# Per-tile bookkeeping for layer 2 of the CIN tower: how each group of four tiles divides between full-precision, Pool-split and Vector-split work, with the weight layout, preparation and matmul order that follow from it

A Trainium2 kernel in raw Bass, reviewed for correctness before it was run.

## The reference

~~~python
import numpy as np
import jax
import jax.numpy as jnp
def _softmax(x, axis=-1):
    return jax.nn.softmax(x, axis=axis)
def _gelu(x):
    return jax.nn.gelu(x, approximate=True)
def _silu(x):
    return jax.nn.silu(x)
def _sigmoid(x):
    return jax.nn.sigmoid(x)
def _layernorm(x, axis=-1, eps=1e-05):
    m = jnp.mean(x, axis=axis, keepdims=True)
    v = jnp.var(x, axis=axis, keepdims=True)
    return (x - m) / jnp.sqrt(v + eps)
def _scatter_add(tgt, idx, src, axis=0):
    return tgt.at[idx].add(src)
def _segment_sum(src, seg, n):
    return jax.ops.segment_sum(src, seg, n)
kernel_name = 'mk_dlrm_tower_d1_rec_r8_a84aa4'
def setup_inputs(seed: int=0):
    np.random.seed(seed)
    _w = jnp.asarray
    def _rec_inputs():
        import jax
        import jax.numpy as jnp
        _tk = jax.random.key(seed)
        dense_ctx = jax.random.normal(jax.random.fold_in(_tk, 190), (512, 16), jnp.float32)
        ids = jnp.stack([jax.random.randint(jax.random.fold_in(_tk, 200 + f), (512,), 0, v, jnp.int32) for f, v in enumerate([125000, 12500, 125000, 125000, 1000, 1250, 1000, 1000, 12500, 12500, 1250, 1000, 1250, 1000, 12500, 1250, 125000, 125000, 12500, 1250, 125000, 1000, 12500, 12500, 125000, 1000, 1250, 1250, 1250, 1000, 1000, 1000])], axis=1)
        tbl_0 = 0.05 * jax.random.normal(jax.random.fold_in(_tk, 500 + 0), (125000, 32), jnp.float32)
        tbl_1 = 0.05 * jax.random.normal(jax.random.fold_in(_tk, 500 + 1), (12500, 32), jnp.float32)
        tbl_2 = 0.05 * jax.random.normal(jax.random.fold_in(_tk, 500 + 2), (125000, 32), jnp.float32)
        tbl_3 = 0.05 * jax.random.normal(jax.random.fold_in(_tk, 500 + 3), (125000, 32), jnp.float32)
        tbl_4 = 0.05 * jax.random.normal(jax.random.fold_in(_tk, 500 + 4), (1000, 32), jnp.float32)
        tbl_5 = 0.05 * jax.random.normal(jax.random.fold_in(_tk, 500 + 5), (1250, 32), jnp.float32)
        tbl_6 = 0.05 * jax.random.normal(jax.random.fold_in(_tk, 500 + 6), (1000, 32), jnp.float32)
        tbl_7 = 0.05 * jax.random.normal(jax.random.fold_in(_tk, 500 + 7), (1000, 32), jnp.float32)
        tbl_8 = 0.05 * jax.random.normal(jax.random.fold_in(_tk, 500 + 8), (12500, 32), jnp.float32)
        tbl_9 = 0.05 * jax.random.normal(jax.random.fold_in(_tk, 500 + 9), (12500, 32), jnp.float32)
        tbl_10 = 0.05 * jax.random.normal(jax.random.fold_in(_tk, 500 + 10), (1250, 32), jnp.float32)
        tbl_11 = 0.05 * jax.random.normal(jax.random.fold_in(_tk, 500 + 11), (1000, 32), jnp.float32)
        tbl_12 = 0.05 * jax.random.normal(jax.random.fold_in(_tk, 500 + 12), (1250, 32), jnp.float32)
        tbl_13 = 0.05 * jax.random.normal(jax.random.fold_in(_tk, 500 + 13), (1000, 32), jnp.float32)
        tbl_14 = 0.05 * jax.random.normal(jax.random.fold_in(_tk, 500 + 14), (12500, 32), jnp.float32)
        tbl_15 = 0.05 * jax.random.normal(jax.random.fold_in(_tk, 500 + 15), (1250, 32), jnp.float32)
        tbl_16 = 0.05 * jax.random.normal(jax.random.fold_in(_tk, 500 + 16), (125000, 32), jnp.float32)
        tbl_17 = 0.05 * jax.random.normal(jax.random.fold_in(_tk, 500 + 17), (125000, 32), jnp.float32)
        tbl_18 = 0.05 * jax.random.normal(jax.random.fold_in(_tk, 500 + 18), (12500, 32), jnp.float32)
        tbl_19 = 0.05 * jax.random.normal(jax.random.fold_in(_tk, 500 + 19), (1250, 32), jnp.float32)
        tbl_20 = 0.05 * jax.random.normal(jax.random.fold_in(_tk, 500 + 20), (125000, 32), jnp.float32)
        tbl_21 = 0.05 * jax.random.normal(jax.random.fold_in(_tk, 500 + 21), (1000, 32), jnp.float32)
        tbl_22 = 0.05 * jax.random.normal(jax.random.fold_in(_tk, 500 + 22), (12500, 32), jnp.float32)
        tbl_23 = 0.05 * jax.random.normal(jax.random.fold_in(_tk, 500 + 23), (12500, 32), jnp.float32)
        tbl_24 = 0.05 * jax.random.normal(jax.random.fold_in(_tk, 500 + 24), (125000, 32), jnp.float32)
        tbl_25 = 0.05 * jax.random.normal(jax.random.fold_in(_tk, 500 + 25), (1000, 32), jnp.float32)
        tbl_26 = 0.05 * jax.random.normal(jax.random.fold_in(_tk, 500 + 26), (1250, 32), jnp.float32)
        tbl_27 = 0.05 * jax.random.normal(jax.random.fold_in(_tk, 500 + 27), (1250, 32), jnp.float32)
        tbl_28 = 0.05 * jax.random.normal(jax.random.fold_in(_tk, 500 + 28), (1250, 32), jnp.float32)
        tbl_29 = 0.05 * jax.random.normal(jax.random.fold_in(_tk, 500 + 29), (1000, 32), jnp.float32)
        tbl_30 = 0.05 * jax.random.normal(jax.random.fold_in(_tk, 500 + 30), (1000, 32), jnp.float32)
        tbl_31 = 0.05 * jax.random.normal(jax.random.fold_in(_tk, 500 + 31), (1000, 32), jnp.float32)
        _rk = jax.random.fold_in(_tk, 7)
        W_top1 = 0.0606339 * jax.random.normal(jax.random.fold_in(_tk, 801), (272, 512), jnp.float32)
        W_top2 = 0.0441942 * jax.random.normal(jax.random.fold_in(_tk, 802), (512, 256), jnp.float32)
        W_top3 = 0.0625 * jax.random.normal(jax.random.fold_in(_tk, 803), (256, 1), jnp.float32)
        b_top1 = jnp.zeros((512,), jnp.float32)
        b_top2 = jnp.zeros((256,), jnp.float32)
        return (dense_ctx, ids, tbl_0, tbl_1, tbl_2, tbl_3, tbl_4, tbl_5, tbl_6, tbl_7, tbl_8, tbl_9, tbl_10, tbl_11, tbl_12, tbl_13, tbl_14, tbl_15, tbl_16, tbl_17, tbl_18, tbl_19, tbl_20, tbl_21, tbl_22, tbl_23, tbl_24, tbl_25, tbl_26, tbl_27, tbl_28, tbl_29, tbl_30, tbl_31, W_top1, b_top1, W_top2, b_top2, W_top3)
    dense_ctx, ids, tbl_0, tbl_1, tbl_2, tbl_3, tbl_4, tbl_5, tbl_6, tbl_7, tbl_8, tbl_9, tbl_10, tbl_11, tbl_12, tbl_13, tbl_14, tbl_15, tbl_16, tbl_17, tbl_18, tbl_19, tbl_20, tbl_21, tbl_22, tbl_23, tbl_24, tbl_25, tbl_26, tbl_27, tbl_28, tbl_29, tbl_30, tbl_31, W_top1, b_top1, W_top2, b_top2, W_top3 = _rec_inputs()
    def _L0_rec_setup():
        import jax, jax.numpy as jnp
        import numpy as np
        B, F, D = (512, 32, 32)
        LAYER_SIZE = [128, 128]
        def _cin_forward(inputs, filters):
            x0 = inputs
            prev = inputs
            outs = []
            for W in filters:
                z = jnp.einsum('bhd,bmd->bhmd', x0, prev)
                b, h, m, d = z.shape
                z = z.reshape(b, h * m, d)
                cur = jnp.einsum('bpd,pn->bnd', z, W[0])
                cur = jax.nn.relu(cur)
                prev = cur
                outs.append(cur)
            result = jnp.concatenate(outs, axis=1)
            return jnp.sum(result, axis=-1)
        key = jax.random.key(seed)
        k1, k2, k3 = jax.random.split(key, 3)
        inputs = jax.random.normal(k1, (B, F, D), dtype=jnp.float32)
        field_nums = [F] + LAYER_SIZE
        filter_0 = jax.random.normal(k2, (1, field_nums[0] * field_nums[0], field_nums[1]), dtype=jnp.float32) * 0.05
        filter_1 = jax.random.normal(k3, (1, field_nums[0] * field_nums[1], field_nums[2]), dtype=jnp.float32) * 0.05
        return {'inputs': inputs, 'filter_0': filter_0, 'filter_1': filter_1}
    _L0_rec_all = _L0_rec_setup()
    _L0_rec_in = {k: v for k, v in _L0_rec_all.items() if k in ('filter_0', 'filter_1')}
    del _L0_rec_all
    return {'dense_ctx': dense_ctx, 'ids': ids, 'tbl_0': tbl_0, 'tbl_1': tbl_1, 'tbl_2': tbl_2, 'tbl_3': tbl_3, 'tbl_4': tbl_4, 'tbl_5': tbl_5, 'tbl_6': tbl_6, 'tbl_7': tbl_7, 'tbl_8': tbl_8, 'tbl_9': tbl_9, 'tbl_10': tbl_10, 'tbl_11': tbl_11, 'tbl_12': tbl_12, 'tbl_13': tbl_13, 'tbl_14': tbl_14, 'tbl_15': tbl_15, 'tbl_16': tbl_16, 'tbl_17': tbl_17, 'tbl_18': tbl_18, 'tbl_19': tbl_19, 'tbl_20': tbl_20, 'tbl_21': tbl_21, 'tbl_22': tbl_22, 'tbl_23': tbl_23, 'tbl_24': tbl_24, 'tbl_25': tbl_25, 'tbl_26': tbl_26, 'tbl_27': tbl_27, 'tbl_28': tbl_28, 'tbl_29': tbl_29, 'tbl_30': tbl_30, 'tbl_31': tbl_31, 'W_top1': W_top1, 'b_top1': b_top1, 'W_top2': W_top2, 'b_top2': b_top2, 'W_top3': W_top3, 'L0_rec_filter_0': _L0_rec_in['filter_0'], 'L0_rec_filter_1': _L0_rec_in['filter_1']}
def reference(dense_ctx, ids, tbl_0, tbl_1, tbl_2, tbl_3, tbl_4, tbl_5, tbl_6, tbl_7, tbl_8, tbl_9, tbl_10, tbl_11, tbl_12, tbl_13, tbl_14, tbl_15, tbl_16, tbl_17, tbl_18, tbl_19, tbl_20, tbl_21, tbl_22, tbl_23, tbl_24, tbl_25, tbl_26, tbl_27, tbl_28, tbl_29, tbl_30, tbl_31, W_top1, b_top1, W_top2, b_top2, W_top3, L0_rec_filter_0, L0_rec_filter_1):
    import jax
    import jax.numpy as jnp
    def _L0_rec_ref(inputs, filter_0, filter_1):
        import jax, jax.numpy as jnp
        import numpy as np
        B, F, D = (512, 32, 32)
        LAYER_SIZE = [128, 128]
        def _cin_forward(inputs, filters):
            x0 = inputs
            prev = inputs
            outs = []
            for W in filters:
                z = jnp.einsum('bhd,bmd->bhmd', x0, prev)
                b, h, m, d = z.shape
                z = z.reshape(b, h * m, d)
                cur = jnp.einsum('bpd,pn->bnd', z, W[0])
                cur = jax.nn.relu(cur)
                prev = cur
                outs.append(cur)
            result = jnp.concatenate(outs, axis=1)
            return jnp.sum(result, axis=-1)
        return _cin_forward(inputs, (filter_0, filter_1))
    e = jnp.stack([tbl_0[ids[:, 0]], tbl_1[ids[:, 1]], tbl_2[ids[:, 2]], tbl_3[ids[:, 3]], tbl_4[ids[:, 4]], tbl_5[ids[:, 5]], tbl_6[ids[:, 6]], tbl_7[ids[:, 7]], tbl_8[ids[:, 8]], tbl_9[ids[:, 9]], tbl_10[ids[:, 10]], tbl_11[ids[:, 11]], tbl_12[ids[:, 12]], tbl_13[ids[:, 13]], tbl_14[ids[:, 14]], tbl_15[ids[:, 15]], tbl_16[ids[:, 16]], tbl_17[ids[:, 17]], tbl_18[ids[:, 18]], tbl_19[ids[:, 19]], tbl_20[ids[:, 20]], tbl_21[ids[:, 21]], tbl_22[ids[:, 22]], tbl_23[ids[:, 23]], tbl_24[ids[:, 24]], tbl_25[ids[:, 25]], tbl_26[ids[:, 26]], tbl_27[ids[:, 27]], tbl_28[ids[:, 28]], tbl_29[ids[:, 29]], tbl_30[ids[:, 30]], tbl_31[ids[:, 31]]], axis=1)
    z = _L0_rec_ref(e, L0_rec_filter_0, L0_rec_filter_1)
    z = z.reshape(z.shape[0], -1)
    h = jnp.concatenate([z, dense_ctx], axis=1)
    h = jnp.maximum(h @ W_top1 + b_top1, 0.0)
    h = jnp.maximum(h @ W_top2 + b_top2, 0.0)
    y = h @ W_top3
    return y
_drawn_inputs = setup_inputs
def setup_inputs(seed=0):
    import zlib
    import numpy as np
    out = dict(_drawn_inputs(seed))
    spreads = {'b_top1': (0.0, 0.444), 'b_top2': (0.0, 0.428)}
    factors = {'tbl_0': 6.166,
     'tbl_1': 6.499,
     'tbl_2': 6.13,
     'tbl_3': 5.814,
     'tbl_4': 6.361,
     'tbl_5': 6.36,
     'tbl_6': 5.843,
     'tbl_7': 6.016,
     'tbl_8': 5.94,
     'tbl_9': 6.291,
     'tbl_10': 6.097,
     'tbl_11': 6.265,
     'tbl_12': 5.853,
     'tbl_13': 5.848,
     'tbl_14': 6.185,
     'tbl_15': 5.947,
     'tbl_16': 6.602,
     'tbl_17': 6.093,
     'tbl_18': 6.242,
     'tbl_19': 6.286,
     'tbl_20': 5.743,
     'tbl_21': 6.196,
     'tbl_22': 6.09,
     'tbl_23': 6.24,
     'tbl_24': 6.226,
     'tbl_25': 6.135,
     'tbl_26': 6.006,
     'tbl_27': 6.335,
     'tbl_28': 6.204,
     'tbl_29': 6.111,
     'tbl_30': 5.762,
     'tbl_31': 5.755,
     'L0_rec_filter_1': 8.0}
    for name, (base, spread) in spreads.items():
        noise = np.random.default_rng([zlib.crc32(name.encode()), seed]).standard_normal(out[name].shape)
        drawn = base * np.exp(spread * noise) if base else spread * noise
        out[name] = jnp.asarray(drawn.astype(out[name].dtype))
    for name, factor in factors.items():
        out[name] = (out[name] * factor).astype(out[name].dtype)
    return out
~~~

## The kernel before

This version passed the check below.

~~~python
from contextlib import ExitStack
import numpy as np
import concourse.bass as bass
from concourse import mybir
F32 = mybir.dt.float32
F32R = mybir.dt.float32r
I32 = mybir.dt.int32
ALU = mybir.AluOpType
ACT = mybir.ActivationFunctionType
AX = mybir.AxisListType
B, F, D = 512, 32, 32
N = 128
COLS = 512
CB = COLS // D
CHUNKS = B // CB
GATHERS = CB * F // 128
WRAP = F // 2
GROUPS = 8
SUB = 4
RING = 4
FULL, POOL, VEC = "F", "P", "V"
KIND = "FPPVPFPP"
SPLIT = [g for g in range(GROUPS) if KIND[g] != FULL]
WHOLE = [g for g in range(GROUPS) if KIND[g] == FULL]
BY_POOL = [g for g in range(GROUPS) if KIND[g] == POOL]
BY_VEC = [g for g in range(GROUPS) if KIND[g] == VEC]
H1, H2, DENSE = 512, 256, 16
EARLY = (CHUNKS - 2) * CB
def upto(kinds, g):
    return kinds.index(g) + 1
def build_cin_tower(nc, tables, ids, dense_t, w0_a, w0_b, w0_a16, w0_b16, w1, w_top1, b_top1,
                    w_top2, b_top2, w_top3, out):
    ctx = ExitStack()
    with ctx:
        def sb(name, shape, dt=F32):
            return ctx.enter_context(nc.sbuf_tensor(name, shape, dt))
        def ps(name, shape):
            return ctx.enter_context(nc.psum_tensor(name, shape, F32))
        def sem(name):
            return ctx.enter_context(nc.semaphore(name))
        x_dram = nc.dram_tensor("x_dram", [CHUNKS, F + WRAP, COLS], F32, kind="Internal").ap()
        ids_base = sb("ids_base", [128, 2, CHUNKS * GATHERS], I32)
        rows = sb("rows", [128, CHUNKS * GATHERS], I32)
        rows_now = sb("rows_now", [128, 2, GATHERS], I32)
        gathered = sb("gathered", [128, 2, GATHERS, D])
        A = sb("A", [128, GROUPS, COLS])
        R = sb("R", [128, 4, COLS])
        X = sb("X", [128, 2, COLS])
        Bm = sb("Bm", [128, 2, SUB, COLS])
        z1 = sb("z1", [128, 4, COLS])
        z16 = sb("z16", [128, COLS])
        z16_parts = sb("z16_parts", [128, COLS], F32R)
        v = sb("v", [128, COLS])
        z = sb("z", [128, RING, SUB * COLS])
        z_hi = sb("z_hi", [128, RING, SUB * COLS], F32R)
        z_lo = sb("z_lo", [128, RING, SUB * COLS], F32R)
        w0 = sb("w0", [128, 4, N])
        w016 = sb("w016", [128, N])
        w016_parts = sb("w016_parts", [128, N], F32R)
        w1_full = sb("w1_full", [128, max(len(WHOLE), 1), SUB * N])
        w1_hi = sb("w1_hi", [128, max(len(SPLIT), 1), SUB * N], F32R)
        w1_lo = sb("w1_lo", [128, max(len(SPLIT), 1), SUB * N], F32R)
        s1 = sb("s1", [128, B])
        s2 = sb("s2", [128, B])
        dense = sb("dense", [DENSE, B])
        wt1 = sb("wt1", [128, 2, H1])
        wt1_dense = sb("wt1_dense", [DENSE, H1])
        wt2 = sb("wt2", [128, H1 // 128, H2])
        wt3 = sb("wt3", [128, H2 // 128])
        bt1 = sb("bt1", [128, H1 // 128])
        bt2 = sb("bt2", [128, H2 // 128])
        y = sb("y", [1, B])
        w0_other = z[:, RING - 1, 0:4 * N].rearrange("p (t n) -> p t n", n=N)
        w016_other = z[:, RING - 1, 4 * N:5 * N]
        w1_raw = z[:, 0:2, :].rearrange("p r (g n) -> p (r g) n", n=SUB * N)
        h1 = R
        h2 = z1[:, 0:H2 // 128, :]
        A_ps = ps("A_ps", [128, 2, COLS])
        X_ps = ps("X_ps", [128, COLS])
        acc1 = ps("acc1", [128, COLS])
        acc2 = ps("acc2", [128, 2, COLS])
        top = ps("top", [128, 2, COLS])
        ids_in = sem("ids_in")
        w0_in = sem("w0_in")
        w1_in = sem("w1_in")
        tower_in = sem("tower_in")
        rows_ready = sem("rows_ready")
        rows_staged = sem("rows_staged")
        gather_done = [sem(f"gather_done{p}") for p in range(2)]
        x_written = sem("x_written")
        r_loaded = sem("r_loaded")
        a_loaded = [sem(f"a_loaded{h}") for h in range(2)]
        b_loaded = sem("b_loaded")
        w0_summed = sem("w0_summed")
        w016_hi_ready = sem("w016_hi_ready")
        w016_lo_ready = sem("w016_lo_ready")
        w1_hi_ready = sem("w1_hi_ready")
        w1_lo_ready = sem("w1_lo_ready")
        x_copied = sem("x_copied")
        a_copied = sem("a_copied")
        z1_ready = sem("z1_ready")
        z16_ready = sem("z16_ready")
        z16_hi_ready = sem("z16_hi_ready")
        z16_lo_ready = sem("z16_lo_ready")
        l1_done = sem("l1_done")
        u_ready = sem("u_ready")
        s1_ready = sem("s1_ready")
        z_ready = sem("z_ready")
        z_hi_ready = sem("z_hi_ready")
        z_lo_pool = sem("z_lo_pool")
        z_lo_vec = sem("z_lo_vec")
        mm_done = sem("mm_done")
        v_ready = sem("v_ready")
        s2_ready = sem("s2_ready")
        top_done = sem("top_done")
        h_ready = sem("h_ready")
        y_ready = sem("y_ready")
        out_written = sem("out_written")
        def wait_count(eng, s, count):
            if not (isinstance(count, int) and count <= 0):
                eng.wait_ge(s, count)
        def steps(eng, step):
            step(0, 0, 0)
            step(1, 0, 1)
            with eng.Fori(1, CHUNKS // 2 - 2) as i:
                for p in range(2):
                    step(2 * i + p, i, p)
            for c in range(CHUNKS - 4, CHUNKS):
                step(c, c // 2, c % 2)
        def exists(c, ahead):
            return not isinstance(c, int) or c + ahead < CHUNKS
        AT_X = {False: 1, True: 4}
        AT_L1 = {False: 1, True: 4}
        AT_U, AT_V, AT_S1, AT_S2 = 5, 1, 7, 3
        units = [(1, m) for m in range(H1 // 128)] + [(2, m) for m in range(H2 // 128)] + [(3, 0)]
        U = len(units)
        block = ctx.enter_context(nc.Block())
        @block.sync
        def _(sp):
            def write_x(n_half, q):
                sp.wait_ge(gather_done[q], 16 * GATHERS * (n_half + 1))
                n = 2 * n_half + q
                src = gathered[:, q, :, :].rearrange("p j d -> p (j d)")
                sp.dma_start(x_dram[n, 0:F, :].rearrange("f (s c) -> (f s) c", s=4), src)\
                    .then_inc(x_written, 16)
                sp.dma_start(x_dram[n, F:F + WRAP, :].rearrange("f (s c) -> (f s) c", s=4), src[0:4 * WRAP, :])\
                    .then_inc(x_written, 16)
            def load_r(n_half, q):
                n = 2 * n_half + q
                wait_count(sp, z1_ready, n)
                wait_count(sp, x_copied, n)
                sp.wait_ge(x_written, 32 * (n + 1))
                x = x_dram[n, :, :]
                for k in range(4):
                    rot = bass.AP(tensor=x.tensor, offset=x.offset + 4 * k * COLS, ap=[[COLS, F], [1, 4 * COLS]],
                                  runtime_checks=x.runtime_checks)
                    sp.dma_start(R[F * k:F * k + F, :, :].rearrange("p t c -> p (t c)"), rot).then_inc(r_loaded, 16)
                    two = bass.AP(tensor=x.tensor, offset=x.offset, ap=[[COLS, F], [WRAP * COLS, 2], [1, COLS]],
                                  runtime_checks=x.runtime_checks)
                    sp.dma_start(X[F * k:F * k + F, :, :], two).then_inc(r_loaded, 16)
            def load_a(n, half):
                for k in range(4):
                    g0 = half * GROUPS // 2
                    src = x_dram[n, 8 * k + g0:8 * k + g0 + GROUPS // 2, :].rearrange("f c -> (f c)")
                    sp.dma_start(A[32 * k:32 * k + 32, g0:g0 + GROUPS // 2, :].rearrange("p g c -> p (g c)"),
                                 src.partition_broadcast(32)).then_inc(a_loaded[half], 16)
            def load_b(p):
                for j in range(1, SUB):
                    cut = 128 - 32 * j
                    sp.dma_start(Bm[0:cut, p, j, :], Bm[32 * j:128, p, 0, :]).then_inc(b_loaded, 16)
                    sp.dma_start(Bm[cut:128, p, j, :], Bm[0:32 * j, p, 0, :]).then_inc(b_loaded, 16)
            sp.dma_start(ids_base[:, :, :], ids).then_inc(ids_in, 16)
            write_x(0, 0)
            load_r(0, 0)
            load_a(0, 0)
            sp.wait_ge(u_ready, 1)
            load_b(0)
            load_a(0, 1)
            write_x(0, 1)
            load_r(0, 1)
            for dst, src in ((wt1[:, :, :], w_top1[0:2 * N, :].rearrange("(k p) n -> p k n", p=128)),
                             (wt1_dense[:, :], w_top1[2 * N:2 * N + DENSE, :]),
                             (wt2[:, :, :], w_top2.rearrange("(k p) n -> p k n", p=128)),
                             (wt3[:, :], w_top3), (bt1[:, :], b_top1), (bt2[:, :], b_top2), (dense[:, :], dense_t)):
                sp.dma_start(dst, src).then_inc(tower_in, 16)
            def step(c, i, p):
                if exists(c, 2):
                    write_x(i + 1, p)
                    load_r(i + 1, p)
                if exists(c, 1):
                    sp.wait_ge(a_copied, GROUPS * c + GROUPS // 2)
                    load_a(c + 1, 0)
                    sp.wait_ge(u_ready, c + 2)
                    load_b(1 - p)
                    sp.wait_ge(a_copied, GROUPS * c + GROUPS)
                    load_a(c + 1, 1)
            steps(sp, step)
            sp.wait_ge(y_ready, 2)
            sp.dma_start(out.rearrange("b o -> o b"), y[:, :]).then_inc(out_written, 16)
            sp.wait_ge(out_written, 16)
        @block.gpsimd
        def _(pool):
            def stage_rows(n_half, q):
                n = 2 * n_half + q
                wait_count(pool, x_written, 32 * (n - 1))
                pool.tensor_copy(rows_now[:, q, :], rows[:, bass.ds(GATHERS * n, GATHERS)]).then_inc(rows_staged, 1)
                pool.wait_ge(rows_staged, n + 1)
            def gather(q, j):
                pool.indirect_dma_start(gathered[:, q, j, :], None, tables,
                                        bass.IndirectOffsetOnAxis(ap=rows_now[:, q, j:j + 1], axis=0))\
                    .then_inc(gather_done[q], 16)
            pool.wait_ge(ids_in, 16)
            pool.tensor_tensor(rows[:, :], ids_base[:, 0, :], ids_base[:, 1, :], ALU.add).then_inc(rows_ready, 1)
            pool.wait_ge(rows_ready, 1)
            for n_half, q in ((0, 0), (0, 1), (1, 0)):
                stage_rows(n_half, q)
                for j in range(GATHERS):
                    gather(q, j)
            def step(c, i, p):
                n_half, q = i + 1 + p, 1 - p
                if exists(c, 3):
                    stage_rows(n_half, q)
                for n in range(max(GATHERS, len(BY_POOL))):
                    if n < len(BY_POOL):
                        g = BY_POOL[n]
                        pool.wait_ge(z_hi_ready, len(SPLIT) * c + upto(SPLIT, g))
                        wait_count(pool, mm_done, GROUPS * c + g - RING + 1)
                        pool.tensor_tensor(z_lo[:, g % RING, :], z[:, g % RING, :], z_hi[:, g % RING, :].bitcast(F32),
                                           ALU.subtract).then_inc(z_lo_pool, 1)
                    if n < GATHERS and exists(c, 3):
                        gather(q, n)
            steps(pool, step)
        @block.scalar
        def _(act):
            def copy_x(c):
                act.wait_ge(r_loaded, 128 * (c + 1))
                wait_count(act, z1_ready, c)
                act.activation(X_ps[:, :], X[:, 0, :], ACT.Copy).then_inc(x_copied, 1)
            def round_z16(c):
                act.wait_ge(z16_ready, c + 1)
                wait_count(act, l1_done, c)
                act.activation(z16_parts[:, :], z16[:, :], ACT.Copy).then_inc(z16_hi_ready, 1)
            def relu_u(c, p):
                act.wait_ge(l1_done, c + 1)
                wait_count(act, z_ready, GROUPS * (c - 1))
                wait_count(act, s1_ready, c - 1)
                act.activation(Bm[:, p, 0, :], acc1[:, :], ACT.Relu).then_inc(u_ready, 1)
            def relu_v(c, p):
                act.wait_ge(mm_done, GROUPS * (c + 1))
                wait_count(act, s2_ready, c)
                act.activation(v[:, :], acc2[:, p, :], ACT.Relu).then_inc(v_ready, 1)
            def copy_a(c, g):
                act.wait_ge(a_loaded[g // (GROUPS // 2)], 64 * (c + 1))
                wait_count(act, z_ready, GROUPS * c + g - 1)
                act.activation(A_ps[:, g % 2, :], A[:, g, :], ACT.Copy).then_inc(a_copied, 1)
            def unit_out(n, b0, b1, count):
                layer, m = units[n]
                act.wait_ge(top_done, count)
                src = top[:, n % 2, 0:b1 - b0]
                if layer == 1:
                    act.activation(h1[:, m, b0:b1], src, ACT.Relu, bias=bt1[:, m:m + 1]).then_inc(h_ready, 1)
                elif layer == 2:
                    act.activation(h2[:, m, b0:b1], src, ACT.Relu, bias=bt2[:, m:m + 1]).then_inc(h_ready, 1)
                else:
                    act.activation(y[:, b0:b1], src[0:1, :], ACT.Copy).then_inc(y_ready, 1)
            act.dma_start(w0[:, :, :], w0_a).then_inc(w0_in, 16)
            act.dma_start(w016[:, :], w0_a16).then_inc(w0_in, 16)
            act.dma_start(w0_other, w0_b).then_inc(w0_in, 16)
            act.dma_start(w016_other, w0_b16).then_inc(w0_in, 16)
            act.dma_start(w1_raw[:, 0:len(SPLIT), :], w1[:, 0:len(SPLIT), :]).then_inc(w1_in, 16)
            act.dma_start(w1_full[:, :, :], w1[:, len(SPLIT):GROUPS, :]).then_inc(w1_in, 16)
            act.wait_ge(w0_summed, 1)
            act.activation(w016_parts[:, :], w016[:, :], ACT.Copy).then_inc(w016_hi_ready, 1)
            act.wait_ge(w1_in, 32)
            for n in range(len(SPLIT)):
                act.activation(w1_hi[:, n, :], w1_raw[:, n, :], ACT.Copy).then_inc(w1_hi_ready, 1)
            copy_x(0)
            round_z16(0)
            copy_a(0, 0)
            relu_u(0, 0)
            def step(c, i, p):
                first, last = isinstance(c, int) and c == 0, isinstance(c, int) and c == CHUNKS - 1
                for g in range(GROUPS):
                    if g == AT_X[first] - 1 and exists(c, 1):
                        copy_x(c + 1)
                    if g + 1 < GROUPS:
                        copy_a(c, g + 1)
                    elif exists(c, 1):
                        copy_a(c + 1, 0)
                    if g == AT_X[first] and exists(c, 1):
                        round_z16(c + 1)
                    if g in SPLIT:
                        act.wait_ge(z_ready, GROUPS * c + g + 1)
                        wait_count(act, mm_done, GROUPS * c + g - RING + 1)
                        act.activation(z_hi[:, g % RING, :], z[:, g % RING, :], ACT.Copy).then_inc(z_hi_ready, 1)
                    if g == AT_V and not first:
                        relu_v(c - 1, 1 - p)
                    if g == AT_U and exists(c, 1):
                        relu_u(c + 1, 1 - p)
                    if last and g == 0:
                        act.wait_ge(tower_in, 16 * 7)
                    if last and 1 <= g <= U:
                        unit_out(g - 1, 0, EARLY, g)
                if last:
                    for n in range(GROUPS - 1, U):
                        unit_out(n, 0, EARLY, n + 1)
            steps(act, step)
            relu_v(CHUNKS - 1, 1)
            for n in range(U):
                unit_out(n, EARLY, B, U + n + 1)
        @block.vector
        def _(dve):
            def layer1_products(c):
                dve.wait_ge(x_copied, c + 1)
                dve.wait_ge(r_loaded, 128 * (c + 1))
                wait_count(dve, z16_lo_ready, c)
                dve.tensor_tensor(z16[:, :], X_ps[:, :], X[:, 1, :], ALU.mult).then_inc(z16_ready, 1)
                wait_count(dve, l1_done, c)
                dve.tensor_tensor(z1[:, :, :], X_ps[:, :].unsqueeze(1).to_broadcast([128, 4, COLS]), R[:, :, :],
                                  ALU.mult).then_inc(z1_ready, 1)
                dve.wait_ge(z16_hi_ready, c + 1)
                dve.tensor_tensor(z16_parts[64:128, :], z16[64:128, :], z16_parts[64:128, :].bitcast(F32),
                                  ALU.subtract).then_inc(z16_lo_ready, 1)
            def sum_u(c, p):
                dve.wait_ge(u_ready, c + 1)
                dve.tensor_reduce(s1[:, bass.ds(CB * c, CB)], Bm[:, p, 0, :].rearrange("p (b d) -> p b d", d=D), AX.X, ALU.add)\
                    .then_inc(s1_ready, 1)
            def sum_v(c):
                dve.wait_ge(v_ready, c + 1)
                dve.tensor_reduce(s2[:, bass.ds(CB * c, CB)], v[:, :].rearrange("p (b d) -> p b d", d=D), AX.X, ALU.add)\
                    .then_inc(s2_ready, 1)
            def wait_slot_free(c, g):
                before, cc = (g - RING, c) if g >= RING else (g - RING + GROUPS, c - 1)
                if before in WHOLE:
                    wait_count(dve, mm_done, GROUPS * cc + before + 1)
                elif before in BY_POOL:
                    wait_count(dve, z_lo_pool, len(BY_POOL) * cc + upto(BY_POOL, before))
                else:
                    wait_count(dve, z_lo_vec, len(BY_VEC) * cc + upto(BY_VEC, before))
            def low_part(c, g):
                dve.wait_ge(z_hi_ready, len(SPLIT) * c + upto(SPLIT, g))
                wait_count(dve, mm_done, GROUPS * c + g - RING + 1)
                dve.tensor_tensor(z_lo[:, g % RING, :], z[:, g % RING, :], z_hi[:, g % RING, :].bitcast(F32),
                                  ALU.subtract).then_inc(z_lo_vec, 1)
            dve.wait_ge(w0_in, 64)
            dve.tensor_tensor(w016[:, :], w016[:, :], w016_other, ALU.add).then_inc(w0_summed, 1)
            dve.tensor_tensor(w0[:, 1:4, :], w0[:, 1:4, :], w0_other[:, 1:4, :], ALU.add).then_inc(w0_summed, 1)
            for k in range(1, 4):
                dve.tensor_tensor(w0[F * k:F * k + F, 0, :], w0[F * k:F * k + F, 0, :],
                                  w0_other[F * k:F * k + F, 0, :], ALU.add).then_inc(w0_summed, 1)
            dve.wait_ge(w016_hi_ready, 1)
            for k in (1, 3):
                dve.tensor_tensor(w016_parts[F * k:F * k + F, :], w016[F * k:F * k + F, :],
                                  w016_parts[F * k:F * k + F, :].bitcast(F32), ALU.subtract).then_inc(w016_lo_ready, 1)
            dve.wait_ge(w1_hi_ready, len(SPLIT))
            for n in range(len(SPLIT)):
                dve.tensor_tensor(w1_lo[:, n, :], w1_raw[:, n, :], w1_hi[:, n, :].bitcast(F32), ALU.subtract)\
                    .then_inc(w1_lo_ready, 1)
            layer1_products(0)
            dve.wait_ge(w1_lo_ready, len(SPLIT))
            dve.wait_ge(w0_summed, 5)
            def step(c, i, p):
                first = isinstance(c, int) and c == 0
                for g in range(GROUPS):
                    if g == AT_X[first] and exists(c, 1):
                        layer1_products(c + 1)
                    if g == 0:
                        dve.wait_ge(b_loaded, 96 * (c + 1))
                    dve.wait_ge(a_copied, GROUPS * c + g + 1)
                    wait_slot_free(c, g)
                    dve.tensor_tensor(z[:, g % RING, :].rearrange("p (j c) -> p j c", c=COLS),
                                      A_ps[:, g % 2, :].unsqueeze(1).to_broadcast([128, SUB, COLS]),
                                      Bm[:, p, :, :], ALU.mult).then_inc(z_ready, 1)
                    if g - 1 in BY_VEC:
                        low_part(c, g - 1)
                    if first and g == 0:
                        sum_u(0, 0)
                    if g == AT_S2 and not first:
                        sum_v(c - 1)
                    if g == AT_S1 and exists(c, 1):
                        sum_u(c + 1, 1 - p)
                if GROUPS - 1 in BY_VEC:
                    low_part(c, GROUPS - 1)
            steps(dve, step)
            sum_v(CHUNKS - 1)
        @block.tensor
        def _(pe):
            def layer1(c):
                pe.wait_ge(z1_ready, c + 1)
                wait_count(pe, u_ready, c)
                for t in range(4):
                    pe.matmul(acc1[:, :], w0[:, t, :], z1[:, t, :], start=(t == 0), stop=False)
                pe.wait_ge(z16_lo_ready, c + 1)
                pe.matmul(acc1[:, :], w016_parts[:, :], z16_parts[:, :], start=False, stop=True).then_inc(l1_done, 1)
            def group(c, g, p):
                acc = acc2[:, p, :]
                last = g == GROUPS - 1
                if g in WHOLE:
                    pe.wait_ge(z_ready, GROUPS * c + g + 1)
                    w, n = w1_full, WHOLE.index(g)
                    for j in range(SUB):
                        mm = pe.matmul(acc, w[:, n, N * j:N * j + N], z[:, g % RING, COLS * j:COLS * j + COLS],
                                       start=(g == 0 and j == 0), stop=(last and j == SUB - 1))
                    mm.then_inc(mm_done, 1)
                    return
                n = SPLIT.index(g)
                pe.wait_ge(z_hi_ready, len(SPLIT) * c + n + 1)
                for j in range(SUB):
                    for w in (w1_hi, w1_lo):
                        pe.matmul(acc, w[:, n, N * j:N * j + N], z_hi[:, g % RING, COLS * j:COLS * j + COLS],
                                  start=(g == 0 and j == 0 and w is w1_hi), stop=False)
                if g in BY_POOL:
                    pe.wait_ge(z_lo_pool, len(BY_POOL) * c + upto(BY_POOL, g))
                else:
                    pe.wait_ge(z_lo_vec, len(BY_VEC) * c + upto(BY_VEC, g))
                for j in range(SUB):
                    mm = pe.matmul(acc, w1_hi[:, n, N * j:N * j + N], z_lo[:, g % RING, COLS * j:COLS * j + COLS],
                                   start=False, stop=(last and j == SUB - 1))
                mm.then_inc(mm_done, 1)
            def unit(n, b0, b1, h_before):
                layer, m = units[n]
                M = 1 if layer == 3 else 128
                dst = top[0:M, n % 2, 0:b1 - b0]
                if layer == 1:
                    wait_count(pe, h_ready, h_before + n - 1)
                    terms = [(wt1[:, 0, 128 * m:128 * m + 128], s1[:, b0:b1]), (wt1[:, 1, 128 * m:128 * m + 128], s2[:, b0:b1]),
                             (wt1_dense[:, 128 * m:128 * m + 128], dense[:, b0:b1])]
                elif layer == 2:
                    pe.wait_ge(h_ready, h_before + (H1 // 128 if m == 0 else n - 1))
                    terms = [(wt2[:, k, 128 * m:128 * m + 128], h1[:, k, b0:b1]) for k in range(H1 // 128)]
                else:
                    pe.wait_ge(h_ready, h_before + n)
                    terms = [(wt3[:, k:k + 1], h2[:, k, b0:b1]) for k in range(H2 // 128)]
                for k, (w, rhs) in enumerate(terms):
                    mm = pe.matmul(dst, w, rhs, start=(k == 0), stop=(k == len(terms) - 1))
                mm.then_inc(top_done, 1)
            pe.wait_ge(w0_summed, 5)
            pe.wait_ge(w016_lo_ready, 2)
            layer1(0)
            pe.wait_ge(w1_in, 32)
            wait_count(pe, w1_lo_ready, len(SPLIT))
            def step(c, i, p):
                wait_count(pe, v_ready, c - 1)
                first, last = isinstance(c, int) and c == 0, isinstance(c, int) and c == CHUNKS - 1
                if last:
                    pe.wait_ge(tower_in, 16 * 7)
                    pe.wait_ge(s2_ready, CHUNKS - 2)
                    pe.wait_ge(s1_ready, CHUNKS)
                for g in range(GROUPS):
                    group(c, g, p)
                    if g == AT_L1[first] and exists(c, 1):
                        layer1(c + 1)
                    if last and g < U:
                        unit(g, 0, EARLY, 0)
            steps(pe, step)
            pe.wait_ge(s2_ready, CHUNKS)
            pe.wait_ge(y_ready, 1)
            for n in range(U):
                unit(n, EARLY, B, U - 1)
_TABLES = [f"tbl_{f}" for f in range(F)]
def kernel(**inputs):
    import concourse.bacc as bacc
    from concourse.bass_utils import run_bass_kernel_spmd
    tables = np.concatenate([np.asarray(inputs[t]) for t in _TABLES], axis=0)
    sizes = [np.asarray(inputs[t]).shape[0] for t in _TABLES]
    starts = np.array([sum(sizes[:f]) for f in range(F)], np.int32)
    ids = np.asarray(inputs["ids"]).T.reshape(F, CHUNKS, 4, GATHERS).transpose(0, 2, 1, 3).reshape(128, -1)
    row_base = np.broadcast_to(starts[:, None, None], (F, 4, CHUNKS * GATHERS)).reshape(128, -1).astype(ids.dtype)
    w0 = np.asarray(inputs["L0_rec_filter_0"])[0].reshape(F, F, N)
    h = np.arange(F)
    first = np.tile(h[None, :, None], (4, 1, 4))
    other = (first + 4 * np.arange(4)[:, None, None] + np.arange(4)) % F
    half = np.arange(WRAP)
    pad = lambda a: np.tile(np.concatenate([a, np.zeros_like(a)]), (4, 1))
    w1 = np.asarray(inputs["L0_rec_filter_1"])[0].reshape(4, GROUPS, 4, 32, N)
    q, r, g, j = np.ogrid[0:4, 0:32, 0:GROUPS, 0:SUB]
    w1 = w1[q, g, (q + j) % 4, r].reshape(128, GROUPS, SUB * N)[:, SPLIT + WHOLE]
    columns = lambda a, n: np.asarray(a).reshape(n, 128).T
    arrays = {
        "tables": tables,
        "ids": np.stack([ids, row_base], axis=1),
        "dense_t": np.asarray(inputs["dense_ctx"]).T,
        "w0_a": w0[first, other].reshape(128, 4, N),
        "w0_b": w0[other, first].reshape(128, 4, N),
        "w0_a16": pad(w0[half, half + WRAP]),
        "w0_b16": pad(w0[half + WRAP, half]),
        "w1": w1,
        "w_top1": np.asarray(inputs["W_top1"]),
        "b_top1": columns(inputs["b_top1"], H1 // 128),
        "w_top2": np.asarray(inputs["W_top2"]),
        "b_top2": columns(inputs["b_top2"], H2 // 128),
        "w_top3": columns(inputs["W_top3"], H2 // 128),
    }
    arrays = {name: np.ascontiguousarray(a) for name, a in arrays.items()}
    nc = bacc.Bacc("TRN2", target_bir_lowering=False, num_devices=1)
    args = {name: nc.dram_tensor(name, a.shape, mybir.dt.from_np(a.dtype), kind="ExternalInput").ap()
            for name, a in arrays.items()}
    out = nc.dram_tensor("out", (B, 1), F32, kind="ExternalOutput").ap()
    build_cin_tower(nc, **args, out=out)
    return run_bass_kernel_spmd(nc, [arrays], core_ids=[0]).results[0]["out"]
~~~

## The change

The change describes the layer-2 work tile by tile, so that one group may mix full fp32 tiles with tiles whose low part comes from Pool or from Vector. `CUTS`, `TILES_SPLIT` and `TILES_WHOLE` then drive the host-side weight order, the widths of the high and low copies and the matmul sequence. The three weight tensors are indexed by tile, and the high and low weight parts are each made by one wide instruction in place of six. The table in `KIND` keeps the previous assignment of whole groups, so it serves as the baseline for mixed ones.

~~~diff
--- before.py
+++ after.py
@@ -17,14 +17,16 @@
 WRAP = F // 2
 GROUPS = 8
 SUB = 4
 RING = 4
-FULL, POOL, VEC = "F", "P", "V"
-KIND = "FPPVPFPP"
-SPLIT = [g for g in range(GROUPS) if KIND[g] != FULL]
-WHOLE = [g for g in range(GROUPS) if KIND[g] == FULL]
-BY_POOL = [g for g in range(GROUPS) if KIND[g] == POOL]
-BY_VEC = [g for g in range(GROUPS) if KIND[g] == VEC]
+KIND = "FFFF PPPP PPPP VVVV PPPP FFFF PPPP PPPP".split()
+CUTS = [(k.count("P"), k.count("P") + k.count("V")) for k in KIND]
+BY_POOL = [g for g in range(GROUPS) if "P" in KIND[g]]
+BY_VEC = [g for g in range(GROUPS) if "V" in KIND[g]]
+SPLIT = [g for g in range(GROUPS) if CUTS[g][1]]
+WHOLE = [g for g in range(GROUPS) if "F" in KIND[g]]
+TILES_SPLIT = [(g, j) for g in range(GROUPS) for j in range(CUTS[g][1])]
+TILES_WHOLE = [(g, j) for g in range(GROUPS) for j in range(CUTS[g][1], SUB)]
 H1, H2, DENSE = 512, 256, 16
 EARLY = (CHUNKS - 2) * CB
 def upto(kinds, g):
     return kinds.index(g) + 1
@@ -56,11 +58,11 @@
         z_lo = sb("z_lo", [128, RING, SUB * COLS], F32R)
         w0 = sb("w0", [128, 4, N])
         w016 = sb("w016", [128, N])
         w016_parts = sb("w016_parts", [128, N], F32R)
-        w1_full = sb("w1_full", [128, max(len(WHOLE), 1), SUB * N])
-        w1_hi = sb("w1_hi", [128, max(len(SPLIT), 1), SUB * N], F32R)
-        w1_lo = sb("w1_lo", [128, max(len(SPLIT), 1), SUB * N], F32R)
+        w1_full = sb("w1_full", [128, len(TILES_WHOLE), N])
+        w1_hi = sb("w1_hi", [128, len(TILES_SPLIT), N], F32R)
+        w1_lo = sb("w1_lo", [128, len(TILES_SPLIT), N], F32R)
         s1 = sb("s1", [128, B])
         s2 = sb("s2", [128, B])
         dense = sb("dense", [DENSE, B])
         wt1 = sb("wt1", [128, 2, H1])
@@ -71,9 +73,9 @@
         bt2 = sb("bt2", [128, H2 // 128])
         y = sb("y", [1, B])
         w0_other = z[:, RING - 1, 0:4 * N].rearrange("p (t n) -> p t n", n=N)
         w016_other = z[:, RING - 1, 4 * N:5 * N]
-        w1_raw = z[:, 0:2, :].rearrange("p r (g n) -> p (r g) n", n=SUB * N)
+        w1_raw = z[:, 0:2, :].rearrange("p r (t n) -> p (r t) n", n=N)
         h1 = R
         h2 = z1[:, 0:H2 // 128, :]
         A_ps = ps("A_ps", [128, 2, COLS])
         X_ps = ps("X_ps", [128, COLS])
@@ -224,10 +226,11 @@
                     if n < len(BY_POOL):
                         g = BY_POOL[n]
                         pool.wait_ge(z_hi_ready, len(SPLIT) * c + upto(SPLIT, g))
                         wait_count(pool, mm_done, GROUPS * c + g - RING + 1)
-                        pool.tensor_tensor(z_lo[:, g % RING, :], z[:, g % RING, :], z_hi[:, g % RING, :].bitcast(F32),
-                                           ALU.subtract).then_inc(z_lo_pool, 1)
+                        part = slice(0, COLS * CUTS[g][0])
+                        pool.tensor_tensor(z_lo[:, g % RING, part], z[:, g % RING, part],
+                                           z_hi[:, g % RING, part].bitcast(F32), ALU.subtract).then_inc(z_lo_pool, 1)
                     if n < GATHERS and exists(c, 3):
                         gather(q, n)
             steps(pool, step)
         @block.scalar
@@ -266,15 +269,14 @@
             act.dma_start(w0[:, :, :], w0_a).then_inc(w0_in, 16)
             act.dma_start(w016[:, :], w0_a16).then_inc(w0_in, 16)
             act.dma_start(w0_other, w0_b).then_inc(w0_in, 16)
             act.dma_start(w016_other, w0_b16).then_inc(w0_in, 16)
-            act.dma_start(w1_raw[:, 0:len(SPLIT), :], w1[:, 0:len(SPLIT), :]).then_inc(w1_in, 16)
-            act.dma_start(w1_full[:, :, :], w1[:, len(SPLIT):GROUPS, :]).then_inc(w1_in, 16)
+            act.dma_start(w1_raw[:, 0:len(TILES_SPLIT), :], w1[:, 0:len(TILES_SPLIT), :]).then_inc(w1_in, 16)
+            act.dma_start(w1_full[:, :, :], w1[:, len(TILES_SPLIT):, :]).then_inc(w1_in, 16)
             act.wait_ge(w0_summed, 1)
             act.activation(w016_parts[:, :], w016[:, :], ACT.Copy).then_inc(w016_hi_ready, 1)
             act.wait_ge(w1_in, 32)
-            for n in range(len(SPLIT)):
-                act.activation(w1_hi[:, n, :], w1_raw[:, n, :], ACT.Copy).then_inc(w1_hi_ready, 1)
+            act.activation(w1_hi[:, :, :], w1_raw[:, 0:len(TILES_SPLIT), :], ACT.Copy).then_inc(w1_hi_ready, 1)
             copy_x(0)
             round_z16(0)
             copy_a(0, 0)
             relu_u(0, 0)
@@ -291,9 +293,10 @@
                         round_z16(c + 1)
                     if g in SPLIT:
                         act.wait_ge(z_ready, GROUPS * c + g + 1)
                         wait_count(act, mm_done, GROUPS * c + g - RING + 1)
-                        act.activation(z_hi[:, g % RING, :], z[:, g % RING, :], ACT.Copy).then_inc(z_hi_ready, 1)
+                        part = slice(0, COLS * CUTS[g][1])
+                        act.activation(z_hi[:, g % RING, part], z[:, g % RING, part], ACT.Copy).then_inc(z_hi_ready, 1)
                     if g == AT_V and not first:
                         relu_v(c - 1, 1 - p)
                     if g == AT_U and exists(c, 1):
                         relu_u(c + 1, 1 - p)
@@ -332,16 +335,18 @@
             def wait_slot_free(c, g):
                 before, cc = (g - RING, c) if g >= RING else (g - RING + GROUPS, c - 1)
                 if before in WHOLE:
                     wait_count(dve, mm_done, GROUPS * cc + before + 1)
-                elif before in BY_POOL:
+                    return
+                if before in BY_POOL:
                     wait_count(dve, z_lo_pool, len(BY_POOL) * cc + upto(BY_POOL, before))
-                else:
+                if before in BY_VEC:
                     wait_count(dve, z_lo_vec, len(BY_VEC) * cc + upto(BY_VEC, before))
             def low_part(c, g):
                 dve.wait_ge(z_hi_ready, len(SPLIT) * c + upto(SPLIT, g))
                 wait_count(dve, mm_done, GROUPS * c + g - RING + 1)
-                dve.tensor_tensor(z_lo[:, g % RING, :], z[:, g % RING, :], z_hi[:, g % RING, :].bitcast(F32),
+                part = slice(COLS * CUTS[g][0], COLS * CUTS[g][1])
+                dve.tensor_tensor(z_lo[:, g % RING, part], z[:, g % RING, part], z_hi[:, g % RING, part].bitcast(F32),
                                   ALU.subtract).then_inc(z_lo_vec, 1)
             dve.wait_ge(w0_in, 64)
             dve.tensor_tensor(w016[:, :], w016[:, :], w016_other, ALU.add).then_inc(w0_summed, 1)
             dve.tensor_tensor(w0[:, 1:4, :], w0[:, 1:4, :], w0_other[:, 1:4, :], ALU.add).then_inc(w0_summed, 1)
@@ -351,14 +356,13 @@
             dve.wait_ge(w016_hi_ready, 1)
             for k in (1, 3):
                 dve.tensor_tensor(w016_parts[F * k:F * k + F, :], w016[F * k:F * k + F, :],
                                   w016_parts[F * k:F * k + F, :].bitcast(F32), ALU.subtract).then_inc(w016_lo_ready, 1)
-            dve.wait_ge(w1_hi_ready, len(SPLIT))
-            for n in range(len(SPLIT)):
-                dve.tensor_tensor(w1_lo[:, n, :], w1_raw[:, n, :], w1_hi[:, n, :].bitcast(F32), ALU.subtract)\
-                    .then_inc(w1_lo_ready, 1)
+            dve.wait_ge(w1_hi_ready, 1)
+            dve.tensor_tensor(w1_lo[:, :, :], w1_raw[:, 0:len(TILES_SPLIT), :], w1_hi[:, :, :].bitcast(F32),
+                              ALU.subtract).then_inc(w1_lo_ready, 1)
             layer1_products(0)
-            dve.wait_ge(w1_lo_ready, len(SPLIT))
+            dve.wait_ge(w1_lo_ready, 1)
             dve.wait_ge(w0_summed, 5)
             def step(c, i, p):
                 first = isinstance(c, int) and c == 0
                 for g in range(GROUPS):
@@ -391,32 +395,33 @@
                 for t in range(4):
                     pe.matmul(acc1[:, :], w0[:, t, :], z1[:, t, :], start=(t == 0), stop=False)
                 pe.wait_ge(z16_lo_ready, c + 1)
                 pe.matmul(acc1[:, :], w016_parts[:, :], z16_parts[:, :], start=False, stop=True).then_inc(l1_done, 1)
+            OPENS = (w1_full, z, CUTS[0][1]) if CUTS[0][1] < SUB else (w1_hi, z_hi, 0)
+            CLOSES = (w1_full, z, SUB - 1) if not CUTS[-1][1] else \
+                     (w1_hi, z_lo, CUTS[-1][0] - 1 if CUTS[-1][0] else CUTS[-1][1] - 1)
             def group(c, g, p):
                 acc = acc2[:, p, :]
-                last = g == GROUPS - 1
+                def tile(w, kept, zz, j):
+                    return pe.matmul(acc, w[:, kept.index((g, j)), :], zz[:, g % RING, COLS * j:COLS * j + COLS],
+                                     start=(g == 0 and (w, zz, j) == OPENS), stop=(g == GROUPS - 1 and (w, zz, j) == CLOSES))
                 if g in WHOLE:
                     pe.wait_ge(z_ready, GROUPS * c + g + 1)
-                    w, n = w1_full, WHOLE.index(g)
-                    for j in range(SUB):
-                        mm = pe.matmul(acc, w[:, n, N * j:N * j + N], z[:, g % RING, COLS * j:COLS * j + COLS],
-                                       start=(g == 0 and j == 0), stop=(last and j == SUB - 1))
-                    mm.then_inc(mm_done, 1)
-                    return
-                n = SPLIT.index(g)
-                pe.wait_ge(z_hi_ready, len(SPLIT) * c + n + 1)
-                for j in range(SUB):
-                    for w in (w1_hi, w1_lo):
-                        pe.matmul(acc, w[:, n, N * j:N * j + N], z_hi[:, g % RING, COLS * j:COLS * j + COLS],
-                                  start=(g == 0 and j == 0 and w is w1_hi), stop=False)
-                if g in BY_POOL:
-                    pe.wait_ge(z_lo_pool, len(BY_POOL) * c + upto(BY_POOL, g))
-                else:
-                    pe.wait_ge(z_lo_vec, len(BY_VEC) * c + upto(BY_VEC, g))
-                for j in range(SUB):
-                    mm = pe.matmul(acc, w1_hi[:, n, N * j:N * j + N], z_lo[:, g % RING, COLS * j:COLS * j + COLS],
-                                   start=False, stop=(last and j == SUB - 1))
+                    for j in range(CUTS[g][1], SUB):
+                        mm = tile(w1_full, TILES_WHOLE, z, j)
+                if g in SPLIT:
+                    pe.wait_ge(z_hi_ready, len(SPLIT) * c + upto(SPLIT, g))
+                    for j in range(CUTS[g][1]):
+                        tile(w1_hi, TILES_SPLIT, z_hi, j)
+                        tile(w1_lo, TILES_SPLIT, z_hi, j)
+                    if g in BY_VEC:
+                        pe.wait_ge(z_lo_vec, len(BY_VEC) * c + upto(BY_VEC, g))
+                        for j in range(*CUTS[g]):
+                            mm = tile(w1_hi, TILES_SPLIT, z_lo, j)
+                    if g in BY_POOL:
+                        pe.wait_ge(z_lo_pool, len(BY_POOL) * c + upto(BY_POOL, g))
+                        for j in range(CUTS[g][0]):
+                            mm = tile(w1_hi, TILES_SPLIT, z_lo, j)
                 mm.then_inc(mm_done, 1)
             def unit(n, b0, b1, h_before):
                 layer, m = units[n]
                 M = 1 if layer == 3 else 128
@@ -437,9 +442,9 @@
             pe.wait_ge(w0_summed, 5)
             pe.wait_ge(w016_lo_ready, 2)
             layer1(0)
             pe.wait_ge(w1_in, 32)
-            wait_count(pe, w1_lo_ready, len(SPLIT))
+            pe.wait_ge(w1_lo_ready, 1)
             def step(c, i, p):
                 wait_count(pe, v_ready, c - 1)
                 first, last = isinstance(c, int) and c == 0, isinstance(c, int) and c == CHUNKS - 1
                 if last:
@@ -473,9 +478,9 @@
     half = np.arange(WRAP)
     pad = lambda a: np.tile(np.concatenate([a, np.zeros_like(a)]), (4, 1))
     w1 = np.asarray(inputs["L0_rec_filter_1"])[0].reshape(4, GROUPS, 4, 32, N)
     q, r, g, j = np.ogrid[0:4, 0:32, 0:GROUPS, 0:SUB]
-    w1 = w1[q, g, (q + j) % 4, r].reshape(128, GROUPS, SUB * N)[:, SPLIT + WHOLE]
+    w1 = w1[q, g, (q + j) % 4, r].reshape(128, GROUPS * SUB, N)[:, [SUB * g + j for g, j in TILES_SPLIT + TILES_WHOLE]]
     columns = lambda a, n: np.asarray(a).reshape(n, 128).T
     arrays = {
         "tables": tables,
         "ids": np.stack([ids, row_base], axis=1),
~~~

## The check

The check is the build for the chip, then a run in the instruction-level simulator with its race detector on. The run must end, and the outputs must be finite and agree with the reference within bounds. The ways it can end:

A. it passes
B. a data race: two accesses to the same memory (SBUF, PSUM or DRAM) that nothing orders, a PSUM bank conflict among them
C. a semaphore race: a wait that different increments can meet, or an increment or clear that is not ordered with a wait and can change what the wait sees
D. deadlock or hang: instructions wait on each other for ever, whether the build finds the cycle, the simulator stops, or the run times out
E. NaN or inf turns up in an output or on the way
F. wrong values: finite, but they differ from the reference by more than the check allows
G. a read of memory that was never written or still holds another tile's data, or an access out of bounds
H. the build refuses the kernel: no space, an operand or instruction that the hardware rules do not allow, or a check of the builder such as low-precision accumulation
I. the chip stops the program with an error

## The review, before the run

**What the tables evaluate to.** `CUTS` is (0,0), (4,4), (4,4), (0,4), (4,4), (0,0), (4,4), (4,4). `BY_POOL` is [1,2,4,6,7], `BY_VEC` is [3], `SPLIT` has the same six groups as before and `WHOLE` is [0,5]. `TILES_SPLIT` has 24 entries and `TILES_WHOLE` has 8. No group is mixed, so the mixed paths are never taken.

**Weight staging in the ring.** `w1_raw` aliases `z` slots 0 and 1 as 2·16 = 32 tiles, of which 24 are used. The merge `p (r t) n` is regular, because 16·128 = 2048 is the slot stride. `w0_other` and `w016_other` are in slot 3 and do not overlap it.
- ACT reads `w1_raw` after `act.wait_ge(w1_in, 32)`.
- DVE reads it after `dve.wait_ge(w1_hi_ready, 1)`, and the single wide activation makes that one increment.
- The first `z` write follows `dve.wait_ge(w1_lo_ready, 1)`, which covers DVE's own reads and, through `w1_hi_ready`, ACT's.
- PE waits `w1_in` for `w1_full`. It waits `w1_lo_ready` for `w1_lo`, and for `w1_hi` through DVE's wait.

No count of `len(SPLIT)` is left on either weight semaphore, so no wait is stranded at 6.

**Layout.** The host reshapes to (128, 32, N) and picks `SUB * g + j` in the order `TILES_SPLIT + TILES_WHOLE`. The device loads 0:24 into `w1_raw` and `24:` (8 tiles) into `w1_full`. `kept.index((g, j))` is 0..23 and 0..7 in the same order. The comprehension's `g, j` do not disturb the `np.ogrid` arrays. The bytes equal the old `[:, SPLIT + WHOLE]` layout, and SBUF sizes are unchanged (3072 and 1024 floats per partition).

**Loop semaphores.** ACT's part is 0:2048 for each split group. Pool's is 0:2048 for its five groups, and `low_part(3)` covers 0:2048. Each PE group ends in one `mm.then_inc(mm_done, 1)`, with `mm` bound in the whole branch or in a low-part loop. Per chunk, `z_hi_ready` rises by 6, `z_lo_pool` by 5, `z_lo_vec` by 1 and `mm_done` by 8, which match the waits.

**Slot reuse.** `wait_slot_free` returns after `mm_done` for groups 0 and 5. For the others it waits on the one engine that read `z` for the low part, and that engine had waited for ACT's high copy. Writes to `z_hi` and `z_lo` still wait `mm_done` up to g − RING + 1.

**PSUM group.** `OPENS` is `(w1_full, z, 0)`, so `start` falls on group 0, j = 0, the first matmul into bank p of `acc2`. The PSUM page of the Trainium skill requires the clearing flag on the first matmul only, and this keeps to it. `CLOSES` is `(w1_hi, z_lo, 3)`, the last matmul issued in group 7, because the Pool loop runs last. The order within each group equals the old order.

**Least trusted place.** `(w, zz, j) == CLOSES` compares tensor objects by value. In group 0 every pair is identical, so only j decides. In group 7, `z_hi` meets `z_lo` and `w1_lo` meets `w1_hi`. Objects with default equality, or equality that includes the name, compare false, as intended. A false match would only set an extra `stop`, and the PSUM page says that flag acts like no flag on the chip.

**Build rules.** The wide Copy and subtract take 3072 elements per partition from SBUF, within ACT's range. Their F32R outputs are written as F32R, and the 3-D `bitcast` keeps the element size. The open-ended DMA slice and the slice objects in `part` are ordinary indexing.

**Numerics.** The same tiles go through the same precision paths in the same accumulation order, so results should match the version that passed.

Chances: A 0.94, B 0.01, C 0.01, D 0.01, E 0.003, F 0.01, G 0.005, H 0.01, I 0.002.

Forecast: A

## The result

The version passed the check.

## Which parts matter

Each of these was run through the same check:

- the change without its part at lines 270 to 276 (from `act.dma_start(w1_raw[:, 0:len(SPLIT), :], w1[:, 0:len(SPLIT), :]).then`) of the kernel before: was refused by the build ("AssertionError: in_.size() = 32768, out.size() = 131072 in_.shape = (128, 2, 128), out.shape = (128, 8, 128) /   line 505, in kernel: build_cin_tower(nc, **args, out=out) /   line 236, in build_cin_tower: @block.scalar")
- the change without its part at lines 343 to 360 (from `dve.tensor_tensor(z_lo[:, g % RING, :], z[:, g % RING, :], z_hi[:, g %`) of the kernel before: deadlocked ("DeadlockException: Deadlock detected! / simulate(): machine quiescent with 34 timeline(s) still parked — deadlock: /   core 0 I-1342: parked on SemWait { wait: SyncWait { sync_type: semaphore, id: 116, ant_name: Some("w1_hi_ready"), wait_mode: sem_ge_imm, wait_value: Some(6), wait_reg: None }, receive_overhead_ns: 7 }")
- the change without its part at lines 395 to 477 (from `def group(c, g, p):`) of the kernel before: was refused by the build ("IndexError: slice (Some(0), Some(24), None) for dimension 1 is out of range [0, 8] for [128, 8, 512] /   line 503, in kernel: build_cin_tower(nc, **args, out=out) /   line 236, in build_cin_tower: @block.scalar")

## Why

**The same work, held per tile.** `KIND` spells out the earlier "FPPVPFPP" four letters at a time. `CUTS` therefore holds only (0,0), (4,4) and (0,4). Every `part` slice on ACT, Pool and Vector is 0:2048, the whole slot, as before. `TILES_SPLIT` has 6·4 = 24 entries and `TILES_WHOLE` has 8.

**Host order and device order agree.** The host picks `[SUB * g + j for g, j in TILES_SPLIT + TILES_WHOLE]`. The device loads `0:len(TILES_SPLIT)` and `len(TILES_SPLIT):`, and PE finds a tile with `kept.index((g, j))`. All three read the same lists. Two of the runs show how the halves depend on each other:
- With the old ACT lines, `w1[:, len(SPLIT):GROUPS, :]` takes tiles 6 and 7, which is 128·2·128 = 32768 elements. `w1_full` needs 128·8·128 = 131072, and the build refuses the size.
- With the old host layout, `w1` is [128, 8, 512], and the slice 0:24 is out of range.

A wrong order within matching shapes would build and give wrong values; that was not run.

**One increment per weight semaphore.** ACT's single wide activation increments `w1_hi_ready` once. DVE now waits for 1, subtracts once and increments `w1_lo_ready` once. DVE and PE each wait for 1 on that.

The second run shows the slip. ACT's one activation stands first in the code. DVE's old `dve.wait_ge(w1_hi_ready, len(SPLIT))` comes later and asks for 6, which is the parked wait in the message. DVE waits for five increments that ACT never issues. By the code, ACT goes on to `round_z16(0)` and waits for `z16_ready`, which DVE would raise only in `layer1_products(0)`, behind its parked wait.

**Staging in the ring.** `w1_raw` covers `z` slots 0 and 1, 32 tiles with 24 used. The first product into `z` comes after `dve.wait_ge(w1_lo_ready, 1)`. That wait orders DVE's read of `w1_raw` before the write. Through `w1_hi_ready` it also orders ACT's read. A version without it was not run.

**Slots in the loop.** Groups 0 and 5 are freed by `mm_done`. Groups 1, 2, 4, 6 and 7 are freed by `z_lo_pool` and group 3 by `z_lo_vec`. Each low-part instruction first waits for ACT's `z_hi_ready`, so ACT's read of the slot is over too. Per chunk the counters rise by 8, 5, 1 and 6, the multipliers used in the waits.

**Start and stop flags.** Group 0 issues only `(w1_full, z, j)`, so against `OPENS` only j = 0 matches, and `start` falls on the first matmul into the bank. The matmul meant to match passes the very objects stored in `OPENS` or `CLOSES`, and Python's tuple comparison accepts identical objects without calling their own equality. `CLOSES` is `(w1_hi, z_lo, 3)`, which the Pool loop of group 7 issues last. On a chip, if `start` had been lost, a chunk would have added onto the sums that an earlier chunk left in the same bank; not run.

**What is not settled.** The third run stops while the scalar block is built, before PE's block. It says nothing about the new `group` by itself; of the runs shown, only the passing one executes that code. No table with a mixed group was run. A table with no full tile would give `w1_full` a zero dimension, since the old `max(..., 1)` is gone; not run.

## On a chip

The simulator pass does not show how the chip rounds the F32R copies and products that the high and low split relies on; nothing shown settles that. For the start flag, the PSUM page of the Trainium skill says a wrong one gives wrong numbers and no error, so a chip run still needs its own comparison with the reference.

## The review in hindsight

The forecast was right. The deciding step was evaluating the tables to numbers and finding that no group is mixed, which turned the question into whether the new bookkeeping reproduces the old work. The line "No count of `len(SPLIT)` is left on either weight semaphore, so no wait is stranded at 6" names exactly the state that deadlocked when DVE's part was left out. The layout paragraph likewise matched host order, DMA slices and `kept.index`; the other two runs were refused where host shape and DMA slices disagreed.

One step was left weaker than it could be. On `(w, zz, j) == CLOSES` the review leaned, for the pairs that must differ, on how tensor objects compare, "default equality, or equality that includes the name", which nothing shown settles. The match that must be true needs no such assumption, because tuple comparison accepts identical objects first. Its fallback, that an extra `stop` is harmless, rested on what the chip does with the flag, and not on how the simulator treats it.

## What to carry to other kernels

When many instructions are merged into one wide instruction, recount every wait on its semaphore in every engine: a wait left at the old count of six deadlocked here against a single increment. When an array's unit changes from group to tile, move the host order, the tile shape, the DMA slices and the index lookup together; the runs with some of these left old were refused on size or range. Also see where a failed ablation stopped, since a build that dies in an earlier block tests nothing in a later one.
